# Cross-attention, top-one expert routing, windowed attention and slot attention over 2048 tokens

A Trainium2 kernel in Tile, and a series of changes to it. Each change is traced through the code, then its result is given.

The kernel keeps 2048 tokens of width 256 in `x_sb` and first adds cross-attention over 1601 context rows, computed in 16 units of one 512-token block and one group of heads. For each unit, `largest` searches the row maxima with BF16 keys `kb` and queries `qb` ahead of time; the scores then use the split-precision `kt` and `qt`, the scalar engine applies `Exp`, and the tensor engine accumulates the weighted values in `acc`. Most search keys and queries are rearranged through the DRAM tiles `k_rows` and `q_rows` with DMAs on `nc.sync`. After attention come routed experts, windowed attention and slot attention, written as generators that are advanced in turn. Tile tracks the dependencies and slots, while `tc.manual_schedule()` keeps the instructions in the order of the code.

## The inputs

The reference program's inputs, by name, type and shape:

~~~text
x: float32 [1, 2048, 256]
ctx_1024: float32 [1, 1601, 256]
condB_tau: float32 [1]
fside_BxS2_0: float32 [1, 1601]
condB_pt: float32 [1]
_lenS2: int32 [1]
L0_xcond_Wq: float32 [256, 256]
L0_xcond_bq: float32 [256]
L0_xcond_Wk: float32 [256, 256]
L0_xcond_bk: float32 [256]
L0_xcond_Wv: float32 [256, 256]
L0_xcond_bv: float32 [256]
L0_xcond_Wo: float32 [256, 256]
L0_xcond_bo: float32 [256]
L0_ffn_router_w: float32 [8, 256]
L0_ffn_router_b: float32 [8]
L0_ffn_expert_w: float32 [8, 256, 256]
L0_ffn_expert_b: float32 [8, 256]
L1_xcond_W_a: float32 [256, 256]
L1_xcond_W_c: float32 [256, 512]
L1_ffn_slot_init: float32 [64, 256]
L1_ffn_w1: float32 [512, 128]
L1_ffn_b1: float32 [128]
L1_ffn_w2: float32 [128, 64]
L1_ffn_b2: float32 [64]
L1_ffn_tau: float32 [1]
L1_ffn_Wih: float32 [768, 256]
L1_ffn_Whh: float32 [768, 256]
L1_ffn_bih: float32 [768]
L1_ffn_bhh: float32 [768]
L1_ffn_wq: float32 [256, 64]
L1_ffn_bq: float32 [64]
L1_ffn_wk: float32 [256, 64]
L1_ffn_bk: float32 [64]
L1_ffn_wv: float32 [256, 256]
L1_ffn_bv: float32 [256]
L1_ffn_ln_g: float32 [256]
L1_ffn_ln_b: float32 [256]
L1_ffn_wvp: float32 [256, 256]
L1_ffn_bvp: float32 [256]
L1_ffn_wo: float32 [256, 256]
L1_ffn_bo: float32 [256]
~~~

## The kernel

This version passes the check below. Parts that the changes do not touch are left out, as marked.

~~~python
from contextlib import ExitStack
import numpy as np
import concourse.bass as bass
import concourse.tile as tile
from concourse import mybir
from concourse.masks import make_identity
from concourse._compat import with_exitstack
F32 = mybir.dt.float32
F32R = mybir.dt.float32r
BF16 = mybir.dt.bfloat16
I32 = mybir.dt.int32
AF = mybir.ActivationFunctionType
ALU = mybir.AluOpType
AX = mybir.AxisListType
PSUM = bass.MemoryType.PSUM
P = 128
T = 2048
D = 256
S = 1601
NT = T // P
LB = 512
NLB = T // LB
TPB = LB // P
NS = (S + P - 1) // P
H = 16
E = D // H
HP = 32
NG = 4
NE = 8
NSLOT = 64
NW = 64
NK = NW + 1
EPS = 1e-5
HR, W = 64, 3
ROW_OFF, ROW_SHIFT = W * E, W * E + 2
NROW = 3 * E + 4
VW = E + 1
SP = 1608
CH = SP // 4
DP = 13
PADDED = -3e38
def srows(i):
    return min(P, S - i * P)
@with_exitstack
def body(ctx: ExitStack, tc: tile.TileContext, a: dict, out: bass.AP):
    nc = tc.nc
    keep = ctx.enter_context(tc.tile_pool(name="keep", bufs=1))
    work = [ctx.enter_context(tc.tile_pool(name="work", bufs=1))]
    x_sb = keep.tile([P, NT, D], F32, name="x_sb")
    def load(pool, name, cols, engine=None, rows=P, **kw):
        src = a[name]
        n = src.shape[0] // rows
        t = pool.tile([rows, n, cols], F32, name=name + "_sb", **kw)
        (engine or nc.sync).dma_start(t, src.rearrange("(c p) n -> p c n", p=rows))
        return t
    def load_rows(pool, name, rows=P, engine=None):
        t = pool.tile([rows, a[name].shape[0]], F32, name=name + "_b")
        (engine or nc.gpsimd).dma_start(t, a[name].partition_broadcast(rows))
        return t
    ident = keep.tile([P, P], F32, name="ident")
    make_identity(nc, ident)
    mhalf = keep.tile([P, 4], F32, name="mhalf")
    nc.gpsimd.memset(mhalf, -0.5)
    def layer_norm_stats(src, n, rows=P):
        stats = work[0].tile([P, 4, 6], F32, name="ln_stats")
        mv = work[0].tile([P, 4, 2], F32, name="ln_mv")
        for i in range(n):
            nc.vector.bn_stats(stats[:rows, i, :], src[:, i, :])
        for i in range(n):
            nc.vector.bn_aggr(mv[:rows, i, :], stats[:rows, i, :])
        ve = work[0].tile([P, 4], F32, name="ln_ve")
        nc.vector.tensor_scalar_add(ve[:rows, :n], mv[:rows, :n, 1], EPS)
        rstd = work[0].tile([P, 4], F32, name="ln_rstd")
        nc.gpsimd.tensor_tensor(rstd[:rows, :n], ve[:rows, :n], mhalf[:rows, :n], ALU.pow)
        return mv, rstd
    def layer_norm_apply(src, dst, i, stats, rows=P):
        mv, rstd = stats
        nc.vector.tensor_scalar(
            dst[:, i, :], src[:, i, :], mv[:rows, i, 0:1], rstd[:rows, i : i + 1],
            ALU.subtract, ALU.mult,
        )
    def layer_norm(src, dst, n, rows=P):
        stats = layer_norm_stats(src, n, rows)
        for i in range(n):
            layer_norm_apply(src, dst, i, stats, rows)
    def transpose_block(xn, dst, ps_pool, tag):
        for c in range(2):
            ps = ps_pool.tile([P, LB], F32, tag=tag, name="tr_ps")
# ... lines 89 to 96 left out
    xnT = keep.tile([P, 2, LB], F32, name="xnT")
    ew = keep.tile([P, 2, NE * D], F32, name="expert_wT_sb")
    rw = keep.tile([P, 2, NE], F32, name="router_wT_sb")
    rb = keep.tile([P, NE], F32, name="router_b_b")
    eb = keep.tile([NE, D], F32, name="eb")
    rev = keep.tile([P, 1, NE], F32, name="rev")
    gate_0 = keep.tile([P, TPB, NE], F32, name="gate_0")
    def load_experts():
        nc.sync.dma_start(ew, a["expert_wT"].rearrange("(c p) n -> p c n", p=P))
        nc.sync.dma_start(rw, a["router_wT"].rearrange("(c p) n -> p c n", p=P))
        nc.sync.dma_start(rb, a["router_b"].partition_broadcast(P))
        nc.sync.dma_start(eb, a["expert_b"])
        rev_i = work[0].tile([P, 1, NE], I32, name="rev_i", bufs=1)
        nc.gpsimd.iota(rev_i, pattern=[[0, 1], [-1, NE]], base=NE, channel_multiplier=0)
        nc.vector.tensor_copy(rev, rev_i)
    def route(xT, ps, pool, gate):
        full = [P, TPB, NE]
        for t in range(TPB):
            for c in range(2):
                nc.tensor.matmul(
                    ps[:, t, :], xT[:, c, t * P : (t + 1) * P], rw[:, c, :],
                    start=c == 0, stop=c == 1,
                )
        lg = pool.tile(full, F32, name="r_lg")
        nc.vector.tensor_tensor(lg, ps, rb.unsqueeze(1).to_broadcast(full), ALU.add)
        mx = pool.tile([P, TPB, 1], F32, name="r_mx")
        nc.vector.tensor_reduce(mx, lg, AX.X, ALU.max)
        d = pool.tile(full, F32, name="r_d")
        nc.vector.tensor_tensor(d, lg, mx.to_broadcast(full), ALU.subtract)
        nc.scalar.activation(d, d, AF.Exp)
        yield
        w = pool.tile([P, TPB, 1], F32, name="r_w")
        nc.vector.tensor_reduce(w, d, AX.X, ALU.add)
        nc.vector.reciprocal(w, w)
        nc.vector.tensor_tensor(d, lg, mx.to_broadcast(full), ALU.is_equal)
        nc.vector.tensor_tensor(d, d, rev.to_broadcast(full), ALU.mult)
        at = pool.tile([P, TPB, 1], F32, name="r_at")
        nc.vector.tensor_reduce(at, d, AX.X, ALU.max)
        nc.vector.tensor_tensor(gate, d, at.to_broadcast(full), ALU.is_equal)
        nc.vector.tensor_tensor(gate, gate, w.to_broadcast(full), ALU.mult)
        yield
    with (
        tc.tile_pool(name="att", bufs=1) as att,
        tc.tile_pool(name="dram", bufs=1, space=bass.MemoryType.DRAM) as dram,
        tc.tile_pool(name="ps_s", bufs=2, space=PSUM) as ps_s,
        tc.tile_pool(name="ps_a", bufs=1, space=PSUM) as ps_a,
        tc.manual_schedule(),
    ):
        kt_all = att.tile([P, NG, 2, SP], F32R, name="kt")
        kt = [kt_all[:, g] for g in range(NG)]
        v = att.tile([P, NS, H * VW + HP - VW + 1], F32, name="v")
        nq = 3
        qt = [att.tile([P, 2, LB], F32R, name=f"qt{n}") for n in range(nq)]
        ql = [att.tile([P, 2, LB], F32R, name=f"ql{n}") for n in range(nq)]
        hi_lo = [att.tile([P, LB], F32R, name=f"q{w}") for w in ("hi", "lo")]
        kb_all = att.tile([P, NG, 2, SP], BF16, name="kb")
        kb = [kb_all[:, g] for g in range(NG)]
        qb = [att.tile([P, 2, LB], BF16, name=f"qb{n}") for n in range(2)]
        one_two = [att.tile([P, LB], BF16, name=f"qp{w}") for w in range(2)]
        xn = att.tile([P, TPB, D], F32, name="xn")
        def raw(t):
            return t.bitcast(F32) if t.dtype == F32R else t
        k_rows = [dram.tile([P * W, SP], BF16, name=f"k_rows{n}") for n in range(2)]
        q_rows = [
            [
                [dram.tile([P * W, LB], t, name=f"q_rows{b}{n}{t == BF16:d}") for n in range(2)]
# ... lines 163 to 165 left out
        ]
        def store_rows(rows, at, t, span=slice(None)):
            dst = rows.rearrange("(p w) s -> p w s", w=W)[:, at, span]
            src = raw(t)[:, span].unsqueeze(1)
            nc.sync.dma_start(dst, src.to_broadcast([P, dst.shape[1], dst.shape[2]]))
        def head_rows(rows, g, h):
            n = 2 * E * W
            at = h * HR * W + (g % 2) * n
            return rows[at : at + n, :].rearrange("(l r) s -> r l s", l=2)
        def fetch_rows(dst, rows, g):
            for h in range(2):
                nc.sync.dma_start(
                    raw(dst[h * HR : h * HR + W * E]), head_rows(rows, g, h)
                )
        def two():
            return ps_s.tile([P, 2, LB], F32, tag="psc", name="s_ps")
        def small():
            return ps_a.tile([P, LB], F32, tag="pa1", name="a1_ps")
        def big():
            return ps_a.tile([P, 2, LB], F32, tag="pa2", name="a2_ps")
        def turn(ps, src, t, c, n=P):
            nc.tensor.transpose(ps[:, t * P : (t + 1) * P], src[:, t, c * P : c * P + n], ident)
        def largest(u, banks=(2, 1)):
            g = u % NG
            q = qt[u % nq]
            kept = {}
            def scores(n, i):
                if n == 0:
                    kept["mx"] = att.tile([P, 2, TPB, 4, 2], F32, name="mx", bufs=2)
                m = min(banks[i % 2], 64 - n)
                flat = kept["mx"].rearrange("p a t c h -> p (a t c h)")
                if banks[i % 2] == 1:
                    ps = small().unsqueeze(1)
                else:
                    ps = two() if i % 2 else big()
                for k in range(m):
                    h, c = (n + k) % 2, (n + k) // 2 % 4
                    t, pl = (n + k) // 8 % 4, (n + k) // 32
                    rows = slice(h * HR, h * HR + ROW_SHIFT)
                    nc.tensor.matmul(
                        ps[:, k, :CH], qb[u % 2][rows, pl, t * P : (t + 1) * P],
                        kb[g][rows, pl, c * CH : (c + 1) * CH], start=True, stop=True,
                    )
                nc.vector.tensor_reduce(flat[:, n : n + m], ps[:, :m, :CH], AX.X, ALU.max)
            n = i = 0
            while n < 64:
                yield i % 2 == 0, lambda n=n, i=i: scores(n, i)
                n += banks[i % 2]
                i += 1
            def least():
                mx = kept["mx"]
                neg = att.tile([P, 2, TPB, 2], F32, name="neg", bufs=2)
                nsp = kept["nsp"] = att.tile([P, TPB, 2, 2, 2], F32, name="nsp", bufs=2)
                nc.vector.tensor_reduce(
                    neg, mx.rearrange("p a t c h -> p a t h c"), AX.X, ALU.max, negate=True
                )
                view = neg.rearrange("p a t h -> p t a h")
                nc.vector.tensor_copy(nsp[:, :, :, :, 0].bitcast(F32R), view)
                nc.vector.tensor_tensor(
                    nsp[:, :, :, :, 1], view, nsp[:, :, :, :, 0], ALU.subtract
                )
            def turned():
                ps = small()
                nsp = kept["nsp"]
                nT = att.tile([8, LB], F32, name="nT")
                for t in range(TPB):
                    nc.tensor.transpose(
                        ps[:8, t * P : (t + 1) * P],
                        nsp[:, t].rearrange("p a h w -> p (a h w)"), ident,
                    )
                nc.scalar.copy(nT, ps[:8, :])
                for pl in range(2):
                    for h in range(2):
                        r = h * HR + ROW_SHIFT
                        nc.sync.dma_start(
                            raw(q[r : r + 2, pl, :]),
                            nT[(pl * 2 + h) * 2 : (pl * 2 + h) * 2 + 2, :],
                        )
            yield None, least
            yield None, turned
        def first_part(hi, ps, bias):
            nc.scalar.activation(hi, ps, AF.Identity, bias=bias)
        def second_part(lo, hi, ps, bias):
            nc.vector.scalar_tensor_tensor(lo, ps, bias, raw(hi), ALU.add, ALU.subtract)
        with (
            tc.tile_pool(name="proj", bufs=1) as proj,
            tc.tile_pool(name="ps_x", bufs=1, space=PSUM) as ps_x,
        ):
            ctxT = proj.tile([P, 2, SP], F32, name="ctxT")
            ctxT_in = a["ctxT"].rearrange("(c p) s -> p c s", p=P)
            x_in = a["x"].rearrange("(t p) d -> p t d", p=P)
            cols = att.tile([P, 7], F32, name="cols")
            d = proj.tile([P, DP], F32, name="d")
            def load_ctx(engine, half, c):
                s0, sn = half * 2 * CH, (2 * CH, S - 2 * CH)[half]
                engine.dma_start(ctxT[:, c, s0 : s0 + sn], ctxT_in[:, c, s0 : s0 + sn])
            def load_x(engine, lb):
                ts = slice(lb * TPB, (lb + 1) * TPB)
                engine.dma_start(x_sb[:, ts, :], x_in[:, ts, :])
# ... lines 265 to 280 left out
            tau4 = proj.tile([P, 1], F32, name="tau4")
# ... lines 282 to 296 left out
            pick_off = proj.tile([2, P], BF16, name="pick_off")
# ... lines 298 to 304 left out
            less_f = proj.tile([P, P], F32R, name="less_f")
# ... lines 306 to 310 left out
            ones = proj.tile([P, 1], F32, name="ones")
            nc.vector.tensor_reduce(ones, from_ident[:, :, at_off], AX.XY, ALU.add)
            off_t = proj.tile([P, 4, DP], F32R, name="off_t")
            off_b = proj.tile([P, 2, DP], BF16, name="off_b")
            off_rows = [dram.tile([4, P * DP], F32, name="off_rows0"),
                        dram.tile([2, P * DP], BF16, name="off_rows1")]
            idle = ew.rearrange("p c n -> p (c n)")
            off_r = idle[:2, 2 * SP : 2 * SP + SP // 2].bitcast(BF16)
            def offsets():
                nc.vector.tensor_scalar_mul(d, d, 0.25)
                nc.vector.memset(raw(off_t), 1.0)
                for off in (off_b, off_t):
                    nc.vector.tensor_copy(off[:, 0, :], d)
                    nc.vector.tensor_tensor(off[:, 1, :], d, raw(off)[:, 0, :], ALU.subtract)
                for rows, off in zip(off_rows[::-1], (off_b, off_t)):
                    nc.sync.dma_start(rows.rearrange("w (p j) -> p w j", p=P), raw(off))
                nc.sync.dma_start(off_r, off_rows[1][:, :SP])
            def fetch_offsets(rows, dst, g0, g1):
                n = rows.shape[0]
                for h in range(2):
                    r = h * HR + ROW_OFF
                    nc.sync.dma_start(
                        raw(dst[r : r + n, g0:g1]).rearrange("r g l s -> r (g l) s"),
                        rows[:, :SP].unsqueeze(1).to_broadcast([n, 2 * (g1 - g0), SP]),
                    )
            khi = proj.tile([P, SP], F32R, name="khi")
            klo = proj.tile([P, SP], F32R, name="klo")
            k1 = proj.tile([P, SP], BF16, name="k1")
            k2 = proj.tile([P, SP], BF16, name="k2")
            khi_of = khi, idle[:, 0:SP].bitcast(F32R)
            klo_of = klo, idle[:, SP : 2 * SP].bitcast(F32R)
            def keys(n, half, part, ps):
                s0 = (half * 2 + part) * CH
                for c in range(2):
                    nc.tensor.matmul(
                        ps[:, part, :CH], wk[:, c, n * P : (n + 1) * P],
                        ctxT[:, c, s0 : s0 + CH], start=c == 0, stop=c == 1,
                    )
            def pieces(t, half):
                return t[:, half * 2 * CH : (half + 1) * 2 * CH].rearrange(
                    "p (k s) -> p k s", k=2
                )
            def first_keys(n, half, ps, hi):
                first_part(pieces(hi, half), ps[:, :, :CH], bk[:, n : n + 1])
            def second_keys(n, half, ps, hi, lo):
                second_part(
                    pieces(lo, half), pieces(hi, half), ps[:, :, :CH], bk[:, n : n + 1]
                )
            def store_search_keys(n, span=slice(None)):
                store_rows(k_rows[n], slice(0, 2), k1, span)
                store_rows(k_rows[n], slice(2, 3), k2, span)
            def fetch_search_keys(g):
                fetch_rows(kb[g], k_rows[g // 2], g)
            def spread(g):
                hi, lo = khi_of[g // 2], klo_of[g // 2]
                for w, t in ((1, hi), (2, hi), (0, lo)):
                    for h in range(2):
                        for pl in range(2):
                            f = h * HR + (2 * (g % 2) + pl) * E
                            nc.sync.dma_start(
                                raw(kt[g][h * HR + w : h * HR + W * E : W, pl, :]),
                                raw(t[f : f + E, :]),
                            )
            def values(i):
                ps = single()
                n = srows(i)
                for c in range(2):
                    nc.tensor.matmul(
                        ps[:n, :D], ctxT[:, c, i * P : i * P + n], wv[:, c, :],
                        start=c == 0, stop=c == 1,
                    )
                nc.scalar.copy(
                    v[:n, i, : H * VW].rearrange("p (h r) -> p h r", r=VW)[:, :, :E],
                    ps[:n, :D].rearrange("p (h r) -> p h r", r=E),
                )
            def block(lb):
                xb = x_sb[:, lb * TPB : (lb + 1) * TPB, :]
                rstd_of = []
                def stats():
                    rstd_of.append(layer_norm_stats(xb, TPB))
                yield stats
                for half in range(2):
                    def norm(half=half):
                        for t in range(half * 2, half * 2 + 2):
                            layer_norm_apply(xb, xn, t, rstd_of[0])
                    yield norm
                for c in range(2):
                    def turned(c=c):
                        ps = small()
                        for t in range(TPB):
                            turn(ps, xn, t, c)
                        nc.scalar.copy(xnT[:, c, :], ps)
# ... lines 403 to 421 left out
            def store_queries(lb, n):
                search, rows = q_rows[1][lb % 2][n], q_rows[0][lb % 2][n]
                store_rows(search, slice(0, W, 2), one_two[0])
                store_rows(search, slice(1, 2), one_two[1])
                store_rows(rows, slice(0, 2), hi_lo[0])
                store_rows(rows, slice(2, 3), hi_lo[1])
            def take(ps, weights, part, stop=True):
                nc.tensor.matmul(
                    ps, weights, part, start=False, stop=stop, skip_group_check=True
                )
            def all_parts(ps, b):
                for t in (one_two, hi_lo):
                    first_part(t[0], ps, b)
                take(ps, less_b, one_two[0])
                first_part(one_two[1], ps, b)
                take(ps, more_b, one_two[0], False)
                take(ps, less_f, hi_lo[0])
                first_part(hi_lo[1], ps, b)
                store_queries(0, 1)
            turns = []
            def single():
                turns.append(0)
                if len(turns) % 2:
                    return ps_x.tile([P, LB], F32, tag="px", name="x_ps")
                return small()
            def pick_piece(c, pl):
                ps = single()[:, :CH]
                s0 = c * CH
                for k, t in enumerate((k1, k2)):
                    nc.tensor.matmul(
                        ps, pick[:, k, pl, :], t[:, s0 : s0 + CH], start=k == 0, stop=False
                    )
                nc.tensor.matmul(ps, pick_off, off_r[:, s0 : s0 + CH], start=False, stop=True)
                nc.scalar.copy(kb[0][:, pl, s0 : s0 + CH], ps)
            def pick_keys(half, pl, scalar):
                ps = big()
                for part in range(2):
                    s0 = (half * 2 + part) * CH
                    for k, t in enumerate((k1, k2)):
                        nc.tensor.matmul(
                            ps[:, part, :CH], pick[:, k, pl, :], t[:, s0 : s0 + CH],
                            start=k == 0, stop=False,
                        )
                    nc.tensor.matmul(
                        ps[:, part, :CH], pick_off, off_r[:, s0 : s0 + CH],
                        start=False, stop=True,
                    )
                dst = pieces(kb[0][:, pl, :], half)
# ... lines 470 to 474 left out
            def pick_queries(ps, b):
                first_part(one_two[0], ps, b)
                second_part(one_two[1], one_two[0], ps, b)
                kept_q.append((ps, b))
                pick_keys(1, 0, True)
                to = big()
# ... lines 481 to 488 left out
            def residual(lb):
                for t in range(lb * TPB, (lb + 1) * TPB):
                    nc.gpsimd.tensor_tensor(x_sb[:, t, :], x_sb[:, t, :], bo, ALU.add)
            def fill_search(u):
                lb, g = divmod(u, NG)
                fetch_rows(qb[u % 2], q_rows[1][lb % 2][g // 2], g)
            def fill(u):
                lb, g = divmod(u, NG)
                rows = q_rows[0][lb % 2][g // 2]
                fetch_rows(qt[u % nq], rows, g)
                for h in range(2):
                    src = head_rows(rows, g, h).rearrange("(e w) l s -> e w l s", w=W)
                    nc.sync.dma_start(
                        raw(ql[u % nq][h * HR : h * HR + W * E : W]), src[:, W - 1]
                    )
# ... lines 504 to 508 left out
            for part in range(2):
                keys(0, 0, part, ps_of[0])
            first_keys(0, 0, ps_of[0], k1)
            second_keys(0, 0, ps_of[0], k1, k2)
            for part in range(2):
                keys(0, 1, part, ps_of[1])
            first[1]()
            first[2]()
            first_keys(0, 1, ps_of[1], k1)
            second_keys(0, 1, ps_of[1], k1, k2)
            store_search_keys(0)
            first[3]()
            first[4]()
            pick_keys(0, 0, False)
            first_keys(0, 0, ps_of[0], khi)
            second_keys(0, 0, ps_of[0], khi, klo)
            first[5]()
            def rest_of_first():
                first_part(hi_lo[0], *kept_q[0])
                first_keys(0, 1, ps_of[1], khi)
                take(kept_q[0][0], less_f, hi_lo[0])
                first_part(hi_lo[1], *kept_q[0])
                store_queries(0, 0)
            def seconds_of_first():
                for part in range(2):
                    s0 = (2 + part) * CH
                    take(ps_of[1][:, part, :CH], less_f, khi[:, s0 : s0 + CH])
                first_keys(0, 1, ps_of[1], klo)
                spread(0)
            def fetch_first():
                fill(0)
                fetch_offsets(off_rows[0], kt_all, 0, 1)
                fetch_offsets(off_rows[1], kb_all, 1, NG)
                fill_search(1)
                fetch_search_keys(1)
                fill(1)
                spread(1)
                fetch_offsets(off_rows[0], kt_all, 1, NG)
            rest = [
                rest_of_first,
                seconds_of_first,
                *(lambda c=c: pick_piece(c, 1) for c in range(4)),
                fetch_first,
                first[6],
            ]
            kept_k = {}
            def other_keys(c):
                ps = kept_k[c] = single()[:, :CH]
                s0 = c * CH
                for k in range(2):
                    nc.tensor.matmul(
                        ps, wk[:, k, P : 2 * P], ctxT[:, k, s0 : s0 + CH],
                        start=k == 0, stop=k == 1,
                    )
                at, b = slice(s0, s0 + CH), bk[:, 1:2]
                for hi in (k1, khi_of[1]):
                    first_part(hi[:, at], ps, b)
                second_part(klo_of[1][:, at], khi_of[1][:, at], ps, b)
            def other_parts(c):
                ps, b, at = kept_k[c], bk[:, 1:2], slice(c * CH, (c + 1) * CH)
                take(ps, less_b, k1[:, at])
                first_part(k2[:, at], ps, b)
            for c in range(4):
                rest += [lambda c=c: other_keys(c), lambda c=c: other_parts(c)]
            def spread_others():
                store_search_keys(1)
                fill(2)
                for g in (2, 3):
                    spread(g)
                    fetch_search_keys(g)
            rest.append(spread_others)
            rest += [lambda i=i: values(i) for i in range(NS)]
            steps = list(largest(0, (2, 2)))
            for n, (_, step) in enumerate(steps):
                step()
                if rest:
                    rest.pop(0)()
            for step in rest:
                step()
            fill_search(2)
            load_x(nc.sync, 1)
        with (
            tc.tile_pool(name="att2", bufs=2) as att2,
            tc.tile_pool(name="esp", bufs=5) as esp,
            tc.tile_pool(name="ps_o", bufs=1, space=PSUM) as ps_o,
        ):
            nat_of = {}
            wo = load(att2, "WoT", D, bufs=1)
            bo = att2.tile([P, D], F32, name="bo", bufs=1)
            nc.sync.dma_start(bo, a["bo"].partition_broadcast(P))
            def bias():
                bvr = att2.tile([P, 2, P], F32, tag="osb", name="bvr")
                for c in range(2):
                    nc.vector.tensor_copy(bvr[:, c, :], bv[:, c : c + 1].to_broadcast([P, P]))
                ps = small()
                for c in range(2):
                    nc.tensor.matmul(
                        ps[:, :D], bvr[:, c, :], wo[:, c, :], start=c == 0, stop=c == 1
                    )
                nc.vector.tensor_tensor(bo, bo, ps[:, :D], ALU.add)
                residual(0)
            NU = NLB * NG
            ahead = [step for u in range(1, NU) for step in largest(u)]
            LEAD, PER, NSL = 6, 22, 2 * NS
            def due(n):
                return min(1.1 * (n + 1), PER * (n + 1 + LEAD) / NSL)
            later, shift, free = [], [], 0
            nat_of = {}
            def finish(u, acc):
                lb, g = divmod(u, NG)
                osb = att2.tile([P, TPB, P], F32, name="osb")
                nc.scalar.copy(osb.rearrange("p t q -> p (t q)"), acc)
                if g == 0:
                    nat_of[lb] = att2.tile([P, TPB, D], F32, name="nat", bufs=1)
                nat = nat_of[lb]
                def rows():
# ... lines 625 to 628 left out
                    rec = att2.tile([P, TPB, NG, 1], F32, name="rec")
# ... lines 630 to 639 left out
                aT = att2.tile([P, 2, LB], F32, name="aT", bufs=1)
                for c in range(2):
                    def turned(c=c):
                        ps = small()
                        for t in range(TPB):
                            turn(ps, nat, t, c)
                        nc.scalar.copy(aT[:, c, :], ps)
# ... lines 647 to 660 left out
            def block_0():
                steps = list(block(0))[:5]
                routed = []
                def begin():
                    ps = small()[:, : TPB * NE].rearrange("p (t e) -> p t e", e=NE)
                    routed.append(route(xnT, ps, att2, gate_0))
                    next(routed[0])
                return steps + [begin, lambda: next(routed[0])]
            def weigh(u, i, acc, es):
                n = srows(i)
# ... lines 671 to 680 left out
            for u in range(NU):
                acc = None
                for i in range(NS):
                    if (u, i) == (0, 1):
                        later.append(bias)
                        for lb in range(2, NLB):
                            load_x(nc.sync, lb)
                    if (u, i) == (2, 0):
                        load_experts()
                    if (u, i) == (NU - 3, 2):
                        later.extend(block_0())
                    if u % NG == 0 and i == 2 and u // NG + 1 < NLB:
                        later.extend(block(u // NG + 1))
                        later.append(lambda lb=u // NG + 1: residual(lb))
                    n = srows(i)
                    es = []
                    for pl in range(2):
                        slot = (u * NS + i) * 2 + pl
                        one = two_banks = None
                        ready = later and slot >= free
                        if done < due(slot) and ahead and not (ready and done + 1 > due(slot)):
                            two_banks = ahead.pop(0)[1]
                            done += 1
                            if ahead and ahead[0][0] is False:
                                one = ahead.pop(0)[1]
                            if ahead and ahead[0][0] is None:
# ... lines 707 to 718 left out
                        e = esp.tile([P, 2, LB], F32, name="es")
                        nc.scalar.activation(e[:n], ps[:n], AF.Exp)
                        es.append(e)
                        if pl == 1:
                            if two_banks:
# ... lines 724 to 728 left out
                        if shift:
                            shift.pop(0)()
                        elif ready and (not two_banks or slot > free or len(later) > 6):
                            later.pop(0)()
                            free = slot + (2 if len(later) > 3 else 3)
                    if i == 0:
                        acc = ps_o.tile([P, LB], F32, tag="po", name="acc")
                    before = (u, i, acc, es)
                if u + nq < NU:
                    assert u % NG != 1 or len(later) < 2, (u, len(later))
                    fill(u + nq)
                    fill_search(u + nq)
            weigh(*before)
            while later:
                later.pop(0)()
    late = ctx.enter_context(tc.tile_pool(name="late", bufs=1))
    moe = ctx.enter_context(tc.tile_pool(name="moe", bufs=2))
    work[0] = ctx.enter_context(tc.tile_pool(name="work4", bufs=4))
    slot = ctx.enter_context(tc.tile_pool(name="slot", bufs=1))
    y_pool = ctx.enter_context(tc.tile_pool(name="ps_y", bufs=3, space=PSUM))
    ps_pool = ctx.enter_context(tc.tile_pool(name="ps", bufs=4, space=PSUM))
    si_pool = ctx.enter_context(tc.tile_pool(name="ps_si", bufs=1, space=PSUM))
    ctx.enter_context(tc.manual_schedule())
    def bank(shape, name):
        return ps_pool.tile(shape, F32, tag="ps", name=name)
    ctx_sb = late.tile([P, NS, D], F32, name="ctx_sb")
    nfull = S // P
    nc.sync.dma_start(
        ctx_sb[:, :nfull, :], a["ctx"][: nfull * P, :].rearrange("(i p) d -> p i d", p=P)
    )
    nc.sync.dma_start(ctx_sb[: S - nfull * P, nfull, :], a["ctx"][nfull * P :, :])
    wa = load(late, "W_aT", D)
    wc = load(late, "W_cT", D)
# ... lines 762 to 771 left out
    slen_i = late.tile([P, 1], I32, name="slen_i")
    nc.gpsimd.dma_start(slen_i, a["slen"].partition_broadcast(P))
    pt = load_rows(late, "pt")
    b1 = late.tile([P, 1], F32, name="b1")
# ... lines 776 to 778 left out
    s_nat = late.tile([NSLOT, D], F32, name="s_nat")
    nc.gpsimd.dma_start(s_nat, a["slot"])
    bih = load_rows(late, "bih", NSLOT)
    bhh = load_rows(late, "bhh", NSLOT)
    bsq = late.tile([NSLOT, 1], F32, name="bsq")
    nc.gpsimd.dma_start(bsq, a["bsq"])
    bsk = late.tile([NSLOT, 1], F32, name="bsk")
# ... lines 786 to 790 left out
    sv2 = late.tile([NSLOT + 1, D], F32, name="sv2")
    nc.gpsimd.dma_start(sv2[NSLOT : NSLOT + 1, :], a["bso"])
    def normed(lb, xn, xT):
        xb = x_sb[:, lb * TPB : (lb + 1) * TPB, :]
        stats = layer_norm_stats(xb, TPB)
        yield
        for t in range(TPB):
            layer_norm_apply(xb, xn, t, stats)
        yield
        for c in range(2):
# ... lines 801 to 808 left out
    def turned_gate(lb):
        gate = gate_of[lb]
        ps = bank([NE, LB], "g_ps")
        for t in range(TPB):
            nc.tensor.transpose(ps[:, t * P : (t + 1) * P], gate[:, t, :], ident)
        gT = moe.tile([NE, LB], F32, name="gT")
        nc.scalar.copy(gT, ps)
        return gT
    def front(lb):
        xn = moe.tile([P, TPB, D], F32, name="xn2")
        xT = moe.tile([P, 2, LB], F32, name="xT2")
        yield from normed(lb, xn, xT)
        turned_of[lb] = xT
        ps = bank([P, TPB, NE], "r_ps")
        gate_of[lb] = moe.tile([P, TPB, NE], F32, name="r_gate")
        yield from route(xT, ps, moe, gate_of[lb])
    def experts(lb):
# ... lines 826 to 828 left out
        for t in range(TPB):
            tok = slice(t * P, (t + 1) * P)
            for pair in range(NE // 2):
                ps = y_pool.tile([P, 2, D], F32, tag="y", name="y_ps")
# ... lines 833 to 847 left out
            if t % 2:
                ps = y_pool.tile([P, 2, D], F32, tag="y", name="eb_ps")
# ... lines 850 to 855 left out
    def window():
        slen = late.tile([P, 1], F32, name="slen")
        nc.vector.tensor_copy(slen, slen_i)
        lo = late.tile([P, 1], F32, name="lo")
        nc.vector.tensor_scalar(lo, pt, -16.0, 0.0, ALU.add, ALU.max)
        hi = late.tile([P, 1], F32, name="hi")
        nc.vector.tensor_scalar(hi, pt, 16.0, slen, ALU.add, ALU.min)
        base = late.tile([P, 1], F32, name="base")
        nc.vector.tensor_scalar(base, lo, -1.0, 0.0, ALU.add, ALU.max)
        nc.vector.tensor_scalar(base, base, float(S - NW), None, ALU.min)
        base_i = late.tile([P, 1], I32, name="base_i")
        nc.vector.tensor_copy(base_i, base)
        nc.vector.tensor_copy(base, base_i)
        at_i = late.tile([NW, 1], I32, name="at_i")
        nc.gpsimd.iota(at_i, pattern=[[0, 1]], base=0, channel_multiplier=1)
        at = late.tile([NW, 1], F32, name="at")
        nc.vector.tensor_copy(at, at_i)
        nc.vector.tensor_tensor(at, at, base[:NW, :], ALU.add)
        nc.vector.tensor_copy(at_i, at)
        ew_w = late.tile([NW, D], F32, name="ew_w")
# ... lines 876 to 879 left out
        def in_window(pos, n, name):
            t = late.tile([P, n], F32, name=name)
            nc.vector.tensor_scalar(t, pos, lo, None, ALU.is_ge)
            nc.vector.scalar_tensor_tensor(t, pos, hi, t, ALU.is_le, ALU.mult)
            return t
        def gauss(pos, n, name):
            t = late.tile([P, n], F32, name=name)
            nc.vector.tensor_scalar_sub(t, pos, pt)
            nc.vector.tensor_tensor(t, t, t, ALU.mult)
            nc.scalar.activation(t, t, AF.Exp, scale=-1.0 / 128.0)
            return t
        posr_i = late.tile([P, NW], I32, name="posr_i")
        nc.gpsimd.iota(posr_i, pattern=[[1, NW]], base=0, channel_multiplier=0)
        posr = late.tile([P, NW], F32, name="posr")
# ... lines 894 to 897 left out
        neg = late.tile([P, 1, NK], F32, name="negw")
# ... lines 899 to 901 left out
        nout = late.tile([P, 1], F32, name="nout")
        nc.vector.tensor_reduce(nout, inr, AX.X, ALU.add)
        nc.vector.tensor_scalar(nout, nout, -1.0, float(S - 1), ALU.mult, ALU.add)
        row_i = late.tile([P, NS], I32, name="row_i")
        nc.gpsimd.iota(row_i, pattern=[[P, NS]], base=0, channel_multiplier=1)
        row = late.tile([P, NS], F32, name="row")
# ... lines 908 to 912 left out
        one = late.tile([1, 1], F32, name="one")
        nc.gpsimd.memset(one, 1.0)
        yield
        eT = late.tile([P, 2, NW], F32, name="eT")
        gET = late.tile([P, 2, NK], F32, name="gET")
# ... lines 918 to 930 left out
        outside = late.tile([1, D], F32, name="outside")
# ... lines 932 to 939 left out
        m = late.tile([P, 2, NK], F32, name="m3")
# ... lines 941 to 955 left out
        evw = late.tile([NK, D], F32, name="evw")
# ... lines 957 to 959 left out
    def windowed(lb):
        xb = x_sb[:, lb * TPB : (lb + 1) * TPB, :]
        full = [P, TPB, NK]
        xn = moe.tile([P, TPB, D], F32, name="xn3")
        xT = moe.tile([P, 2, LB], F32, name="xT3")
# ... lines 965 to 973 left out
        sc = moe.tile(full, F32, name="sc")
        nc.vector.tensor_tensor(sc, ps, neg.to_broadcast(full), ALU.add)
        mx = moe.tile([P, TPB, 1], F32, name="mx3")
# ... lines 977 to 980 left out
        sm = moe.tile([P, TPB, 1], F32, name="sm3")
# ... lines 982 to 989 left out
        scT = moe.tile([NK, LB], F32, name="scT")
        nc.scalar.copy(scT, ps)
        yield
        for half in range(2):
            ps = bank([P, 2, D], "o3_ps")
            for tt in range(2):
                tok = slice((half * 2 + tt) * P, (half * 2 + tt + 1) * P)
                for c in range(2):
                    nc.tensor.matmul(
                        ps[:, tt, :], xT[:, c, tok], wc[:, 2 + c, :],
                        start=c == 0, stop=False,
                    )
                nc.tensor.matmul(ps[:, tt, :], scT[:, tok], evw, start=False, stop=True)
            th = moe.tile([P, 2, D], F32, name="th")
            nc.scalar.activation(th, ps, AF.Tanh)
# ... lines 1005 to 1007 left out
    xn4 = slot.tile([P, NT, D + 1], F32, name="xn4")
    nc.gpsimd.memset(xn4[:, :, D : D + 1], 1.0)
    aT = slot.tile([NSLOT + 1, T], F32, name="aT4")
    psi = si_pool.tile([NSLOT, D + 1], F32, name="si_ps")
    hidden = {}
    def slots():
        smT = slot.tile([P, 2, 1], F32, name="smT")
# ... lines 1015 to 1025 left out
        brz = slot.tile([NSLOT, 2 * D], F32, name="brz")
# ... lines 1027 to 1034 left out
        hn = slot.tile([NSLOT, D], F32, name="hn")
# ... lines 1036 to 1043 left out
    def weights(lb):
# ... lines 1045 to 1047 left out
        xT = moe.tile([P, 2, LB], F32, name="xT4")
# ... lines 1049 to 1052 left out
        hT = moe.tile([P, LB], F32, name="hT")
# ... lines 1054 to 1060 left out
        lg = moe.tile(full, F32, name="lg4")
# ... lines 1062 to 1064 left out
        mx8 = moe.tile([P, TPB, 8], F32, name="mx8")
        rest = moe.tile(full, F32, name="rest")
        for t in range(TPB):
            nc.vector.max(mx8[:, t, :], lg[:, t, :])
            nc.vector.match_replace(rest[:, t, :], mx8[:, t, :], lg[:, t, :], -3e38)
        yield
        nc.vector.tensor_tensor(rest, rest, lg, ALU.not_equal)
        nc.vector.tensor_tensor(lg, lg, mx8[:, :, 0:1].to_broadcast(full), ALU.subtract)
        nc.scalar.activation(lg, lg, AF.Exp)
        yield
        alpha = moe.tile([P, TPB, NSLOT + 1], F32, name="alpha")
        nc.gpsimd.memset(alpha[:, :, NSLOT : NSLOT + 1], 1.0)
        nc.vector.tensor_tensor(lg, lg, rest, ALU.mult)
        sm = moe.tile([P, TPB, 1], F32, name="sm4")
        nc.vector.tensor_reduce(sm, lg, AX.X, ALU.add)
# ... lines 1080 to 1092 left out
    def in_turn(*rows):
        rows = [r for r in rows if r is not None]
        while rows:
            for r in list(rows):
                if next(r, rows) is rows:
                    rows.remove(r)
                else:
                    yield
    def after(*rows):
        for r in rows:
            yield from r
# ... lines 1104 to 1116 left out
        pass
    for _ in weights(NLB - 1):
        pass
    den = slot.tile([NSLOT, 1], F32, name="den")
    nc.vector.tensor_scalar_add(den, psi[:, D : D + 1], 1e-8)
    nc.vector.reciprocal(den, den)
    si = slot.tile([NSLOT, D], F32, tag="si", name="si")
    nc.vector.tensor_scalar_mul(si, psi[:, 0:D], den)
    def turned(src, name):
        ps = bank([P, 2, NSLOT], name + "_ps")
        for c in range(2):
            nc.tensor.transpose(
                ps[:, c, :], src[:, c * P : (c + 1) * P], ident[:NSLOT, :NSLOT]
            )
        t = slot.tile([P, 2, NSLOT], F32, name=name)
        nc.vector.tensor_copy(t, ps)
        return t
    siT = turned(si, "siT")
    brz, hn = hidden["gates"]
    psz = bank([NSLOT, 2 * D], "rz_ps")
# ... lines 1137 to 1139 left out
            nc.tensor.matmul(
                ps, siT[:, c, :], wih[:, c, span], start=c == 0, stop=c == 1
            )
    rz = slot.tile([NSLOT, 2 * D], F32, name="rz")
    nc.vector.tensor_tensor(rz, brz, psz, ALU.add)
    nc.scalar.activation(rz, rz, AF.Sigmoid)
    bn = slot.tile([NSLOT, D], F32, tag="si", name="bn")
    nc.vector.tensor_tensor(bn, psn, bih[:, 2 * D : 3 * D], ALU.add)
    nc.vector.tensor_tensor(hn, hn, rz[:, 0:D], ALU.mult)
    nc.vector.tensor_tensor(hn, hn, bn, ALU.add)
    nc.scalar.activation(hn, hn, AF.Tanh)
    sn = slot.tile([NSLOT, D], F32, name="sn")
    nc.vector.tensor_tensor(sn, s_nat, hn, ALU.subtract)
# ... lines 1153 to 1156 left out
    for wt, b, name in ((wsq, bsq, "q4"), (wsk, bsk, "k4")):
# ... lines 1158 to 1160 left out
        t = slot.tile([NSLOT, NSLOT], F32, name=name)
        nc.vector.tensor_scalar_add(t, ps, b)
        qk.append(t)
    psv = bank([NSLOT, D], "v4_ps")
    for c in range(2):
        nc.tensor.matmul(psv, snT[:, c, :], wsv[:, c, :], start=c == 0, stop=c == 1)
    v4 = slot.tile([NSLOT, D], F32, name="v4")
# ... lines 1168 to 1170 left out
    nmx = slot.tile([NSLOT, 1], F32, name="nmx4")
# ... lines 1172 to 1174 left out
    pa = slot.tile([NSLOT, NSLOT], F32, name="pa4")
    ssum = slot.tile([NSLOT, 1], F32, name="ssum")
# ... lines 1177 to 1181 left out
    paT = slot.tile([NSLOT, NSLOT], F32, name="paT")
# ... lines 1183 to 1185 left out
    y = slot.tile([NSLOT, 1, D], F32, name="y4")
# ... lines 1187 to 1195 left out
    sv = slot.tile([NSLOT, D], F32, name="sv")
# ... lines 1197 to 1203 left out
    for t2 in range(NT // 2):
# ... lines 1205 to 1210 left out
        o = moe.tile([P, 2, D], F32, name="o", bufs=3)
        tl = slice(t2 * 2, t2 * 2 + 2)
        nc.vector.tensor_tensor(o, x_sb[:, tl, :], ps, ALU.add)
        nc.sync.dma_start(o_out[:, tl, :], o)
def lay_out(i):
    c = np.ascontiguousarray
    def heads(wT):
        n = wT.shape[0]
        return wT.reshape(n, 2, 4, 2, E).transpose(0, 1, 3, 2, 4).reshape(n, D)
# ... lines 1220 to 1227 left out
    got = {
        "x": i["x"][0],
        "ctx": i["ctx_1024"][0],
        "ctxT": i["ctx_1024"][0].T,
        "pt": i["condB_pt"],
# ... lines 1233 to 1241 left out
        "router_b": i["L0_ffn_router_b"],
        "expert_wT": i["L0_ffn_expert_w"].transpose(2, 0, 1).reshape(D, NE * D),
        "expert_b": i["L0_ffn_expert_b"],
        "W_aT": i["L1_xcond_W_a"].T,
        "W_cT": i["L1_xcond_W_c"].T,
        "slot": i[f + "slot_init"],
        "slotT": i[f + "slot_init"].T,
        "w1": i[f + "w1"],
# ... lines 1250 to 1271 left out
def kernel(**inputs):
# ... lines 1273 to 1276 left out
    for name, v in lay_out({k: np.asarray(v) for k, v in inputs.items()}).items():
        arrays[f"in_{name}"] = v
        args[name] = nc.dram_tensor(
            f"in_{name}", v.shape, mybir.dt.from_np(v.dtype), kind="ExternalInput"
        ).ap()
    out = nc.dram_tensor("out_x", (T, D), F32, kind="ExternalOutput").ap()
# ... lines 1283 to 1287 left out
~~~

## The check

Each version is built for the chip and then run in the instruction-level simulator with its race detector on. The run must end, and the outputs must be finite and agree with the reference within bounds. A version can fail by a data race (a PSUM bank conflict among them), a semaphore race, a deadlock, NaN or inf, wrong values, a read of memory that it has not written, or a refusal by the build. The simulator fills memory that was never written with NaN and refuses most reads of bytes that still belong to an earlier tile. Tile gives a tile its slot at its first write; tiles of one tag take their slots in the order in which the code first writes them, while other ready work may be reordered; a deadlock over slots is found when the kernel is built.

## Change 1, to the kernel above

~~~diff
--- before.py
+++ after.py
@@ -563,20 +563,20 @@
                 at, b = slice(s0, s0 + CH), bk[:, 1:2]
                 for hi in (k1, khi_of[1]):
                     first_part(hi[:, at], ps, b)
-                second_part(klo_of[1][:, at], khi_of[1][:, at], ps, b)
             def other_parts(c):
                 ps, b, at = kept_k[c], bk[:, 1:2], slice(c * CH, (c + 1) * CH)
+                second_part(klo_of[1][:, at], khi_of[1][:, at], ps, b)
                 take(ps, less_b, k1[:, at])
                 first_part(k2[:, at], ps, b)
             for c in range(4):
                 rest += [lambda c=c: other_keys(c), lambda c=c: other_parts(c)]
             def spread_others():
-                store_search_keys(1)
+                fill_search(2)
                 fill(2)
                 for g in (2, 3):
                     spread(g)
                     fetch_search_keys(g)
-            rest.append(spread_others)
+            rest.append(lambda: store_search_keys(1))
             rest += [lambda i=i: values(i) for i in range(NS)]
             steps = list(largest(0, (2, 2)))
             for n, (_, step) in enumerate(steps):
@@ -585,8 +585,6 @@
                     rest.pop(0)()
             for step in rest:
                 step()
-            fill_search(2)
-            load_x(nc.sync, 1)
         with (
             tc.tile_pool(name="att2", bufs=2) as att2,
             tc.tile_pool(name="esp", bufs=5) as esp,
@@ -596,6 +594,8 @@
             wo = load(att2, "WoT", D, bufs=1)
             bo = att2.tile([P, D], F32, name="bo", bufs=1)
             nc.sync.dma_start(bo, a["bo"].partition_broadcast(P))
+            load_x(nc.sync, 1)
+            spread_others()
             def bias():
                 bvr = att2.tile([P, 2, P], F32, tag="osb", name="bvr")
                 for c in range(2):
~~~

The change moves `second_part` into `other_parts`, leaves of `spread_others` only `store_search_keys(1)` in `rest`, and calls `spread_others`, now with `fill_search(2)`, after the `proj` pool closes. Two things are to be checked: whether every buffer that `spread_others` reads still holds its data once `proj` is closed, and whether `second_part` reads `ps` with the full keys before `take` subtracts `k1`.

`fill_search(2)` and `fill(2)` read `q_rows`, and `fetch_search_keys(g)` reads `k_rows[1]`; these are tiles of `dram`, which stays open. `spread(2)` and `spread(3)` read `khi_of[1]` and `klo_of[1]`, views of `idle`, which is `ew` in `keep`. `load_experts` writes `ew` only at `(u, i) == (2, 0)`, later in the code, and Tile orders that write behind the reads. `k1` and `k2` do lie in `proj`, but `store_search_keys(1)` reads them from `rest`, before `proj` closes. The call follows every step of `largest(0)` and precedes the unit loop that reads groups 2 and 3. All sources are live and all destinations are filled in time.

In `other_keys` two matmuls complete `ps`, and `first_part` reads it twice. One step of `largest(0, (2, 2))` comes before `other_parts`; it is one of the 32 score steps, which take tags `psc` or `pa2`, while `ps` has `px` or `pa1`. `other_parts` issues `second_part` ahead of `take`, and Tile keeps the matmul's write behind that vector read. `klo_of[1]` is formed from the full keys.

Verdict: it passes the check.

Result: the version passed the check.

## Change 2, to the kernel above

~~~diff
--- before.py
+++ after.py
@@ -576,7 +576,7 @@
                 for g in (2, 3):
                     spread(g)
                     fetch_search_keys(g)
-            rest.append(spread_others)
+            rest.append(lambda: store_search_keys(1))
             rest += [lambda i=i: values(i) for i in range(NS)]
             steps = list(largest(0, (2, 2)))
             for n, (_, step) in enumerate(steps):
~~~

The change puts a call of `store_search_keys(1)` in `rest` where `spread_others` stood, leaving the definition of `spread_others` as it was. Two things are to be checked: whether `kb[2]` and `kb[3]` are filled by some call before `largest` reads them, and whether `kt[2]`, `kt[3]` and `qt[2]` get their rows before the attention scores read them.

`fetch_search_keys(g)` fills rows 0 to 47 and 64 to 111 of `kb[g]`. `fetch_first` calls it for group 1, and the calls for groups 2 and 3 stand in `spread_others`, which `rest` no longer holds. The lambda in its place only stores `k1` and `k2` to `k_rows[1]`. `fetch_offsets(off_rows[1], kb_all, 1, NG)` still writes the two rows from `ROW_OFF`, 48 and 49 of each half, for groups 1 to 3.

In `largest(2)`, `scores` multiplies by `kb[g][rows, pl, ...]` with `rows` spanning `ROW_SHIFT`, 50 partitions. For `g` 2, 48 of these were never written and two were, so the matmul reads `kb` bytes that hold no data.

`spread(2)`, `spread(3)` and `fill(2)` are lost with the same call, so the key rows of `kt[2]` and `kt[3]` and the query rows of `qt[2]` are missing as well. That second fault is met later: `ahead` runs 22 two-bank steps per 26 slots with a lead of 6, so `largest(2)` reads `kb[2]` before unit 2 reads `kt[2]` and `qt[2]`.

Verdict: it reads memory that it has not written, or goes out of bounds.

Result: the version read memory that it had not written, or went out of bounds.

~~~text
RuntimeError: Attempt to read data for sbuf tensor kb_99 (id: 26) accessed memory that's partially uninitialized
~~~

## Change 3, to the kernel above

~~~diff
--- before.py
+++ after.py
@@ -563,9 +563,9 @@
                 at, b = slice(s0, s0 + CH), bk[:, 1:2]
                 for hi in (k1, khi_of[1]):
                     first_part(hi[:, at], ps, b)
-                second_part(klo_of[1][:, at], khi_of[1][:, at], ps, b)
             def other_parts(c):
                 ps, b, at = kept_k[c], bk[:, 1:2], slice(c * CH, (c + 1) * CH)
+                second_part(klo_of[1][:, at], khi_of[1][:, at], ps, b)
                 take(ps, less_b, k1[:, at])
                 first_part(k2[:, at], ps, b)
             for c in range(4):
@@ -585,8 +585,6 @@
                     rest.pop(0)()
             for step in rest:
                 step()
-            fill_search(2)
-            load_x(nc.sync, 1)
         with (
             tc.tile_pool(name="att2", bufs=2) as att2,
             tc.tile_pool(name="esp", bufs=5) as esp,
~~~

The change moves `second_part` from `other_keys` into `other_parts` and deletes `fill_search(2)` and `load_x(nc.sync, 1)` after the steps. Two things are to be checked: whether `qb[0]` holds the queries of unit 2 when `largest(2)` reads it, and whether block 1 of `x_sb` is loaded by another call before `block(1)` and `residual(1)` use it.

`largest(2)` reads `qb[u % 2]`, which is `qb[0]`, the buffer from which `largest(0)` read the queries of unit 0. The deleted `fill_search(2)` replaced those rows. The call `fill_search(u + nq)` in the unit loop starts at 3, which goes to `qb[1]`, and next serves unit 4. So `largest(2)` sets unit 0's queries against the keys of group 2, and its maxima belong to other products. This is a fault, but the bytes were written, so the read itself stops nothing.

`load_x(nc.sync, 1)` wrote tiles 4 to 7 of `x_sb`. The loop under `(u, i) == (0, 1)` runs `for lb in range(2, NLB)`, so it brings blocks 2 and 3 and leaves block 1 to the deleted line. At `u` 0, `i` 2, `later.extend(block(u // NG + 1))` queues `block(1)`. Its first step, `stats`, calls `layer_norm_stats(xb, TPB)` with `xb` being tiles 4 to 7, and `bn_stats` reads them with no data in them.

The moved `second_part` still precedes `take`. The read of `x_sb` is what the simulator stops at; the stale queries would show only in values.

Verdict: it reads memory that it has not written, or goes out of bounds.

Result: the version read memory that it had not written, or went out of bounds.

~~~text
RuntimeError: Attempt to read data for sbuf tensor x_sb_61 (id: 6) accessed memory that's uninitialized
~~~
